# A change to a kernel

A Trainium2 kernel in raw Bass. Each change is traced through the code before it is run; then its result is given, and at the end why.

## The inputs

From the reference program:

~~~python
kernel_name = 'mk_adj_resnorm_d4_adj_r2_8eb38a'
~~~

The reference program's inputs, by name, type and shape:

~~~text
x: float32 [32, 256, 128]
adj: float32 [256, 256]
L0_gnn_W1: float32 [256, 128]
L0_gnn_b1: float32 [256]
L0_gnn_g1: float32 [256]
L0_gnn_be1: float32 [256]
L0_gnn_W2: float32 [128, 256]
L0_gnn_b2: float32 [128]
L0_gnn_g2: float32 [128]
L0_gnn_be2: float32 [128]
L1_gnn_Wg0: float32 [128, 128]
L1_gnn_bg0: float32 [128]
L1_gnn_Wg1: float32 [128, 128]
L1_gnn_bg1: float32 [128]
L1_gnn_Wih: float32 [4, 512, 128]
L1_gnn_Whh: float32 [4, 512, 128]
L1_gnn_bih: float32 [4, 512]
L1_gnn_bhh: float32 [4, 512]
L2_gnn_W: float32 [128, 384]
L3_gnn_W_lin: float32 [128, 128]
L3_gnn_W_val: float32 [128, 128]
L3_gnn_a: float32 [4, 32]
L3_gnn_W_out: float32 [128, 128]
L3_gnn_src: int32 [256]
L3_gnn_dst: int32 [256]
~~~

## The kernel

This version passes the check below. Parts that the changes do not touch are left out, as marked.

~~~python
from contextlib import ExitStack
import concourse.bass as bass
from concourse import mybir
F32 = mybir.dt.float32
BF16 = mybir.dt.bfloat16
I32 = mybir.dt.int32
ALU = mybir.AluOpType
ACT = mybir.ActivationFunctionType
AX_X = mybir.AxisListType.X
P = 128
EPS = 1e-5
LOG_EPS = 1e-8
NEG = -1e30
PAIR = 2
SLOPE = 0.2
def past(t, k):
    return not isinstance(t, int) or t >= k
def over(eng, total, lag, body, ahead=None, unroll=2):
    ahead = ahead or -(-(lag + 2) // unroll) * unroll
    for t in range(ahead):
        body(t, t % unroll, t // unroll)
    with eng.Fori(ahead // unroll, total // unroll) as k:
        for u in range(unroll):
            body(k * unroll + u, u, k)
    for t in range(total, total + lag):
        body(t, t % unroll, t // unroll)
def inside(t, total):
    return not isinstance(t, int) or 0 <= t < total
def older(t, u, k, lag, total, unroll=2):
    if isinstance(t, int):
        if not 0 <= t - lag < total:
            return None
        return t - lag, (t - lag) % unroll, (t - lag) // unroll
    return t - lag, (u - lag) % unroll, k + (u - lag) // unroll
def cols(t, n):
    return slice(t * n, (t + 1) * n) if isinstance(t, int) else bass.ds(t * n, n)
def build_program(nc, x_tok, x_feat, adj, adj_t, w1_t, w2_t, cols1, cols2, wg0, bg0, wg1, bg1,
                  wih_t, whh_t, bih, bhh, w_qkv, w_lin_t, w_val_t, a, w_out_t, src, dst, edge_cols, out):
    B, N, D = x_tok.shape
    H1 = w1_t.shape[1]
    HB = H1 // P
    NB = N // P
    TOK = B * N
    T = B // PAIR
    W = PAIR * N
    STEPS = wih_t.shape[0]
    HEADS, DH = a.shape
    E = src.shape[0]
    EB = E // P
    assert D == P and W == 512 and HEADS * DH == P and B * HEADS == P and E == N
    with ExitStack() as ctx:
        def sb(name, shape, dt=F32):
            return ctx.enter_context(nc.sbuf_tensor(name, shape, dt))
        def sem(name):
            return ctx.enter_context(nc.semaphore(name))
        bank = [ctx.enter_context(nc.psum_tensor(f"bank{i}", [P, 512], F32)) for i in range(8)]
        X = sb("X", [P, TOK])
        HID = sb("HID", [P, HB, TOK])
        HL = HID[:, 0, :]
        CELL = HID[:, 1, :]
        HST = HID[:, 1, TOK // 2:TOK]
        VV = HID[:, 0, :]
        O = sb("O", [P, TOK])
        w1 = sb("w1", [P, H1])
        w2 = sb("w2", [P, HB, D])
        wg = sb("wg", [P, 2, D])
# ... lines 67 to 72 left out
        wqkv = sb("wqkv", [P, 3 * D])
# ... lines 74 to 82 left out
        ident = sb("ident", [P, P])
        identb = sb("identb", [P, P], BF16)
        cent = sb("cent", [P, P])
        mean1 = sb("mean1", [P, P])
        ones = sb("ones", [P, P])
        mbias = sb("mbias", [P, NB, 2, N], BF16)
        hmask = sb("hmask", [P, HEADS])
        cst = sb("cst", [P, 4])
        deg = sb("deg", [P, 8])
        dinv = sb("dinv", [P, NB])
        ttr = sb("ttr", [P, N])
        ring = sb("ring", [P, 16, 512])
        st1 = sb("st1", [P, HB, T * 6])
        st2 = sb("st2", [P, T * 6])
        bn = sb("bn", [P, 3, 8])
# ... lines 98 to 117 left out
        same = ring[:, 2:5, :].rearrange("p a (b e) -> p (a b) e", b=2)
        ET = aht[:, 0, :].rearrange("p (e c) -> p e c", e=EB)
        AT = aht[:, 1, :].rearrange("p (e c) -> p e c", e=EB)
        den = sb("den", [P, 2, 8])
        dgs = sb("dgs", [P, 2, P])
        bst = sb("bst", [P, 2, 4, 6])
        mv = sb("mv", [P, 2, 4, 2])
        fin = sb("fin", [P, 2, 12])
        names = ["in_adj", "in_w1", "in_w2", "in_x", "in_w", "in_e", "pool_c", "setup_pe", "dch", "ach", "xa0", "xa1",
                 "agg_ready", "agg_copied", "hpre_ready", "h_stored", "stat1", "bn1", "relu_ready", "w2_done",
                 "o_stored", "stat2", "bn2", "tmp_ready"]
        for r in "123":
            names += [f"v{r}", f"cen{r}", f"sq{r}", f"var{r}", f"lg{r}", f"rs{r}", f"ln{r}"]
        names += ["xs_g", "y0_done", "y0_copied", "z0_done", "z0_copied", "y1_done", "y1_copied", "z1_done",
                  "z1_copied", "gates_ready", "gates_read", "prod", "c_done", "tc_ready", "h_done"]
        names += ["xs_a", "qkv", "q_c", "k_c", "v_c", "s_done", "mx", "ex", "rc", "nrm", "tp", "tp_c", "av", "av_c"]
        names += ["xs_e", "xqv", "xq_c", "xv_c", "z_done", "z_c", "lr", "e_done", "e_c",
                  "tr_e", "sm_e", "exd", "att", "tr_a", "at_c",
                  "xs_o", "vt", "vt_c", "yt", "yt_c", "o_pe", "bs", "nm", "aggr_on", "st3", "lgo", "rso", "o_fin", "out0", "out1"]
# ... lines 137 to 140 left out
        h_r = lambda u, j: ring[:, 2 + 2 * u + j, :]
        x_r = lambda u: ring[:, 6 + u, :].rearrange("p (b m f) -> p b m f", b=PAIR, m=NB)
        rows4 = lambda v: v.rearrange("p (q f) -> p q f", q=4)
        v_r = lambda u: ring[:, u, :]
        sq_r = lambda u: ring[:, 4 + u, :]
        xs_r = lambda u: ring[:, 8 + u, :]
        qm = lambda u, h: O[:, (4 * u + h) * 512:(4 * u + h + 1) * 512]
        kr = lambda u: O[:, (8 + u) * 512:(9 + u) * 512]
        vr = lambda u: O[:, (10 + u) * 512:(11 + u) * 512]
        pr = lambda u: O[:, (12 + u) * 512:(13 + u) * 512]
        pt = lambda u: O[:, (14 + u) * 512:(15 + u) * 512]
        QKV_AT = 4
        def unit(t, u, j, lag, total):
            back = 1 if j >= lag else 2
            if isinstance(t, int) and not 0 <= t - back < total:
                return None
            return t - back, (u - back) % 2, (j - lag) % 8
        def win(p, i, c):
            if p == 1:
                return HL[:, cols(c, 512)]
            if p == 3:
                v = HL[:, cols(c, 4 * N)].rearrange("f (b w) -> f b w", b=4)
                return v[:, :, i:3 * (N // 3):3]
            return HL[:, cols(c, 512 * p)].rearrange("f (w p) -> f w p", p=p)[:, :, i]
        LOOPS = []
# ... lines 166 to 173 left out
        def shaped(ap, p, width):
            ap = ap[:, 0:width]
            return ap.rearrange("f (b w) -> f b w", b=4) if p == 3 else ap
        N_E = 16 * (9 + HEADS)
        pool_steps = 0
        @block.sync
        def _(sp):
# ... lines 181 to 184 left out
            def load(t, u, k):
                if past(t, 2):
                    sp.wait_ge(s["agg_ready"], t - 1)
                src_ap = x_tok[t * PAIR:(t + 1) * PAIR] if isinstance(t, int) else x_tok[bass.ds(t * PAIR, PAIR)]
                for b in range(PAIR):
                    sp.dma_start(x_r(u)[:, b], src_ap[b].rearrange("(m p) f -> p m f", p=P)).then_inc(s[f"xa{u}"], 16)
            over(sp, T, 0, load)
            for d, v in ((w2[:, :, :], w2_t.rearrange("(b p) m -> p b m", p=P)),
                         (wg[:, 0, :], wg0), (wg[:, 1, :], wg1)):
                sp.dma_start(d, v).then_inc(s["in_w2"], 16)
            for c in range(4):
                sp.dma_start(X[:, c * TOK // 4:(c + 1) * TOK // 4],
                             x_feat[:, c * TOK // 4:(c + 1) * TOK // 4]).then_inc(s["in_x"], 16)
            for d, v in ((wih[:, :, :], wih_t.rearrange("s p g -> p s g")),
                         (whh[:, :, :], whh_t.rearrange("s p g -> p s g")),
                         (wqkv[:, :], w_qkv), (wlin[:, :], w_lin_t), (wval[:, :], w_val_t), (wout[:, :], w_out_t)):
                sp.dma_start(d, v).then_inc(s["in_w"], 16)
            def store(t, u, k):
                sp.wait_ge(s["o_fin"], t + 1)
                dst_ap = out[t * PAIR:(t + 1) * PAIR] if isinstance(t, int) else out[bass.ds(t * PAIR, PAIR)]
                for b in range(PAIR):
                    sp.dma_start(dst_ap[b].rearrange("(m p) f -> p m f", p=P),
                                 ring[:, 14 + u, :].rearrange("p (b m f) -> p b m f", b=PAIR, m=NB)[:, b])\
                        .then_inc(s[f"out{u}"], 16)
            over(sp, T, 0, store)
            for u in range(2):
                sp.wait_ge(s[f"out{u}"], 16 * PAIR * T // 2)
        @block.gpsimd
        def _(pool):
            nonlocal pool_steps
            n = 0
            def made(ins):
                nonlocal n
                n += 1
                ins.then_inc(s["pool_c"], 1)
                pool.wait_ge(s["pool_c"], n)
            for d, v in ((col1[:, :, :], cols1), (col2[:, :], cols2), (bi[:, :, :], bih), (bh[:, :, :], bhh),
                         (eci[:, :, :], edge_cols)):
                pool.dma_start(d, v).then_inc(s["in_e"], 16)
            for j, v in enumerate((bg0, bg1)):
                pool.dma_start(bgb[:, j, 0, :], v.rearrange("(a f) -> a f", a=1).to_broadcast([P, D]))\
# ... lines 226 to 235 left out
                                    pattern=[[-1, P]], channel_multiplier=1))
            made(pool.memset(ones[:, :], 1.0))
            made(pool.memset(mean1[:, :], 1.0 / D))
            made(pool.memset(hmask[:, :], 0.0))
            for h in range(HEADS):
                made(pool.memset(hmask[h * DH:(h + 1) * DH, h:h + 1], float(DH) ** -0.5))
            made(pool.memset(cst[:, 0:1], EPS))
            made(pool.memset(cst[:, 1:2], LOG_EPS))
            made(pool.iota(ioi[:, :], pattern=[[1, E]], base=0, channel_multiplier=0))
            made(pool.iota(ioci[:, :], pattern=[[P, EB]], base=0, channel_multiplier=1))
            pool_steps = n
            def copies(ln, slot_free, ready):
                def body(t, u, k):
                    pool.wait_ge(s[ln], t + 1)
                    if past(t, 2):
                        pool.wait_ge(s[slot_free], t - 1)
                    pool.tensor_copy(xs_r(u), X[:, cols(t, W)]).then_inc(s[ready], 1)
                over(pool, T, 0, body)
            copies("ln1", "y0_done", "xs_g")
            copies("ln2", "qkv", "xs_a")
            copies("ln3", "xqv", "xs_e")
            pool.wait_ge(s["xqv"], T)
            copies("ln3", "o_pe", "xs_o")
        at = {}
        @block.vector
        def _(dve):
            n = 0
            def link(ins, name=None):
                nonlocal n
                n += 1
                ins.then_inc(s["dch"], 1)
                dve.wait_ge(s["dch"], n)
                if name:
                    at[name] = n
# ... lines 270 to 311 left out
            def stats1(t, u, k):
                dve.wait_ge(s["h_stored"], t + 1)
                for j in range(HB):
                    ins = dve.bn_stats(st1[:, j, cols(t, 6)], HID[:, j, cols(t, W)])
                ins.then_inc(s["stat1"], 1)
            over(dve, T, 0, stats1)
            dve.wait_ge(s["stat1"], T)
# ... lines 319 to 324 left out
            link(dve.tensor_tensor(bn[:, 0:2, 6], bn[:, 0:2, 0], bn[:, 0:2, 4], ALU.mult))
            dve.tensor_tensor(bn[:, 0:2, 5], col1[:, 2, :], bn[:, 0:2, 6], ALU.subtract).then_inc(s["bn1"], 1)
            dve.wait_ge(s["setup_pe"], 2)
            for j in range(2):
# ... lines 329 to 338 left out
            def stats2(t, u, k):
                dve.wait_ge(s["o_stored"], t + 1)
                dve.bn_stats(st2[:, cols(t, 6)], O[:, cols(t, W)]).then_inc(s["stat2"], 1)
# ... lines 342 to 349 left out
            def norm(r, add):
                def body(t, u, k):
                    if inside(t, T):
                        if past(t, 4):
                            dve.wait_ge(s["cen" + r], t - 3)
                        add(t, u).then_inc(s["v" + r], 1)
                    old = older(t, u, k, 2, T, 4)
                    if old:
                        t2, u2, _ = old
                        dve.wait_ge(s["rs" + r], t2 + 1)
                        dve.tensor_tensor(X[:, cols(t2, W)], bank[u2][:, :], sq_r(u2), ALU.mult)\
                            .then_inc(s["ln" + r], 1)
                over(dve, T, 2, body, unroll=4)
            def add1(t, u):
                dve.tensor_scalar(v_r(u), O[:, cols(t, W)], bn[:, 2, 4:5], bn[:, 2, 5:6], ALU.mult, ALU.add)\
                    .then_inc(s["tmp_ready"], 1)
                dve.wait_ge(s["tmp_ready"], t + 1)
                return dve.tensor_tensor(v_r(u), v_r(u), X[:, cols(t, W)], ALU.add)
# ... lines 368 to 420 left out
            norm("2", lambda t, u: dve.tensor_tensor(v_r(u), X[:, cols(t, W)], HL[:, cols(t, W)], ALU.add))
            def attend(t, u, k):
                for j in range(8):
                    if j == QKV_AT and inside(t, T):
                        dve.wait_ge(s["qkv"], t + 1)
                        if past(t, 2):
                            dve.wait_ge(s["av"], 8 * (t - 1))
                        dve.tensor_copy(kr(u), bank[1][:, :]).then_inc(s["k_c"], 1)
                        dve.tensor_copy(vr(u), bank[2][:, :]).then_inc(s["v_c"], 1)
                    w = unit(t, u, j, 0, T)
                    if w:
                        t0, _, j0 = w
                        dve.wait_ge(s["s_done"], 8 * t0 + (j0 + 1))
                        dve.tensor_reduce(den[:, j0 % 2, 0:2], bank[3 + j0 % 2][:, :].rearrange("p (h n) -> p h n", h=2),
                                          AX_X, ALU.max, negate=True).then_inc(s["mx"], 1)
                    w = unit(t, u, j, 1, T)
                    if w:
                        t1, _, j1 = w
                        dve.wait_ge(s["ex"], 8 * t1 + (j1 + 1))
                        dve.reciprocal(den[:, j1 % 2, 4:6], den[:, j1 % 2, 2:4]).then_inc(s["rc"], 1)
                        dve.wait_ge(s["rc"], 8 * t1 + (j1 + 1))
                        for h in range(2):
                            ins = dve.tensor_scalar(pr(j1 % 2)[:, h * N:(h + 1) * N], pr(j1 % 2)[:, h * N:(h + 1) * N],
                                                    den[:, j1 % 2, 4 + h:5 + h], None, ALU.mult)
                        ins.then_inc(s["nrm"], 1)
                    if j == 3:
                        old = older(t, u, k, 2, T)
                        if old:
                            dve.wait_ge(s["av"], 8 * old[0] + 8)
                            dve.tensor_copy(HL[:, cols(old[0], W)], bank[7][:, :]).then_inc(s["av_c"], 1)
            over(dve, T, 2, attend, 4)
            dve.wait_ge(s["av_c"], T)
            norm("3", lambda t, u: dve.tensor_tensor(v_r(u), X[:, cols(t, W)], HL[:, cols(t, W)], ALU.add))
            def edges(t, u, k):
                if inside(t, T):
                    dve.wait_ge(s["xqv"], t + 1)
                    dve.tensor_copy(VV[:, cols(t, W)], bank[2 + u][:, :]).then_inc(s["xv_c"], 1)
                old = older(t, u, k, 1, T)
                if old:
                    t1, u1, _ = old
                    dve.wait_ge(s["z_c"], t1 + 1)
                    if past(t1, 2):
                        dve.wait_ge(s["e_done"], t1 - 1)
                    dve.tensor_tensor(ring[:, 14 + u1, :], bank[4 + u1][:, :], ring[:, 12 + u1, :], ALU.max)\
                        .then_inc(s["lr"], 1)
                old = older(t, u, k, 2, T)
                if old:
                    t2, u2, _ = old
                    dve.wait_ge(s["e_done"], t2 + 1)
                    dve.tensor_copy(ET[:, :, cols(t2, PAIR * HEADS)],
                                    bank[6 + u2][:, 0:EB * PAIR * HEADS].rearrange("p (e c) -> p e c", e=EB))\
                        .then_inc(s["e_c"], 1)
# ... lines 473 to 482 left out
            def scan(o, x, y, first, op0, op1, back):
                v = (lambda z: z[:, ::-1]) if back else (lambda z: z)
                return dve.tensor_tensor_scan(v(o), v(x), v(y), first, op0, op1)
# ... lines 486 to 537 left out
        def _(act):
            n = 0
            def link(ins):
                nonlocal n
                n += 1
                ins.then_inc(s["ach"], 1)
                act.wait_ge(s["ach"], n)
# ... lines 545 to 547 left out
            def agg(t, u, k):
                if inside(t, T):
                    act.wait_ge(s["agg_ready"], t + 1)
                    if past(t, 2):
                        act.wait_ge(s["hpre_ready"], t - 1)
                    act.activation(agg_t(u), bank[u][:, :], ACT.Copy).then_inc(s["agg_copied"], 1)
                old = older(t, u, k, 1, T)
                if old:
                    t1, u1, _ = old
                    act.wait_ge(s["hpre_ready"], t1 + 1)
                    for j in range(HB):
                        ins = act.activation(HID[:, j, cols(t1, W)], bank[2 + 2 * u1 + j][:, :], ACT.Identity,
                                             bias=col1[:, 0, j:j + 1])
                    ins.then_inc(s["h_stored"], 1)
            act.wait_ge(s["in_e"], N_E)
# ... lines 563 to 566 left out
            def layer2(t, u, k):
                if inside(t, T):
                    if past(t, 2):
                        act.wait_ge(s["w2_done"], t - 1)
                    for j in range(HB):
                        ins = act.activation(h_r(u, j), HID[:, j, cols(t, W)], ACT.Relu, scale=bn[:, j, 4:5],
                                             bias=bn[:, j, 5:6])
                    ins.then_inc(s["relu_ready"], 1)
                old = older(t, u, k, 1, T)
# ... lines 576 to 583 left out
            def norm(r):
                def body(t, u, k):
                    if inside(t, T):
                        act.wait_ge(s["cen" + r], t + 1)
                        if past(t, 4):
                            act.wait_ge(s["ln" + r], t - 3)
                        act.activation(sq_r(u), bank[u][:, :], ACT.Square).then_inc(s["sq" + r], 1)
                    old = older(t, u, k, 1, T, 4)
                    if old:
                        t1, u1, _ = old
                        act.wait_ge(s["var" + r], t1 + 1)
                        act.activation(sq_r(u1), bank[4 + u1][:, :], ACT.Ln, bias=cst[:, 0:1])\
                            .then_inc(s["lg" + r], 1)
                        act.wait_ge(s["lg" + r], t1 + 1)
                        act.activation(sq_r(u1), sq_r(u1), ACT.Exp, scale=-0.5).then_inc(s["rs" + r], 1)
                over(act, T, 1, body, unroll=4)
# ... lines 600 to 640 left out
            norm("2")
            def attend(t, u, k):
                for j in range(8):
                    if j == QKV_AT and inside(t, T):
                        act.wait_ge(s["qkv"], t + 1)
                        if past(t, 2):
                            act.wait_ge(s["s_done"], 8 * (t - 1))
                        for h in range(HEADS):
                            ins = act.activation(qm(u, h), bank[0][:, :], ACT.Copy, scale=hmask[:, h:h + 1])
                        ins.then_inc(s["q_c"], 1)
                    w = unit(t, u, j, 0, T)
                    if w:
                        t0, _, j0 = w
                        act.wait_ge(s["mx"], 8 * t0 + (j0 + 1))
                        if j0 >= 2 or past(t0, 1):
                            act.wait_ge(s["tp"], 8 * t0 + (j0 - 1))
                        for h in range(2):
                            ins = act.activation(pr(j0 % 2)[:, h * N:(h + 1) * N],
                                                 bank[3 + j0 % 2][:, h * N:(h + 1) * N], ACT.Exp,
                                                 bias=den[:, j0 % 2, h:h + 1], accum_out=den[:, j0 % 2, 2 + h:3 + h])
                        ins.then_inc(s["ex"], 1)
                    w = unit(t, u, j, 2, T)
                    if w:
                        t2, _, j2 = w
                        act.wait_ge(s["tp"], 8 * t2 + (j2 + 1))
                        if j2 >= 2 or past(t2, 1):
                            act.wait_ge(s["av"], 8 * t2 + (j2 - 1))
                        act.activation(pt(j2 % 2), bank[5 + j2 % 2][:, :], ACT.Copy).then_inc(s["tp_c"], 1)
            over(act, T, 2, attend, 4)
            norm("3")
            def edges(t, u, k):
                if inside(t, T):
                    act.wait_ge(s["xqv"], t + 1)
                    if past(t, 2):
                        act.wait_ge(s["z_done"], t - 1)
                    act.activation(ring[:, 10 + u, :], bank[u][:, :], ACT.Copy).then_inc(s["xq_c"], 1)
                old = older(t, u, k, 1, T)
                if old:
                    t1, u1, _ = old
                    act.wait_ge(s["z_done"], t1 + 1)
                    act.activation(ring[:, 12 + u1, :], bank[4 + u1][:, :], ACT.Copy, scale=SLOPE)\
                        .then_inc(s["z_c"], 1)
# ... lines 683 to 702 left out
        def _(pe):
            def mm(o, l, r, first=True, last=True):
                return pe.matmul(o, l, r, start=first, stop=last)
# ... lines 706 to 740 left out
            def layer2(t, u, k):
                if inside(t, T):
                    pe.wait_ge(s["relu_ready"], t + 1)
                    if past(t, 2):
                        pe.wait_ge(s["o_stored"], t - 1)
                    for j in range(HB):
                        ins = mm(bank[u][:, :], w2[:, j, :], h_r(u, j), j == 0, j == HB - 1)
                    ins.then_inc(s["w2_done"], 1)
            over(pe, T, 0, layer2)
            def norm(r):
                def body(t, u, k):
                    if inside(t, T):
                        pe.wait_ge(s["v" + r], t + 1)
                        if past(t, 4):
                            pe.wait_ge(s["ln" + r], t - 3)
                        mm(bank[u][:, :], cent[:, :], v_r(u)).then_inc(s["cen" + r], 1)
                    old = older(t, u, k, 1, T, 4)
                    if old:
                        t1, u1, _ = old
                        pe.wait_ge(s["sq" + r], t1 + 1)
                        if past(t1, 4):
                            pe.wait_ge(s["lg" + r], t1 - 3)
                        mm(bank[4 + u1][:, :], mean1[:, :], sq_r(u1)).then_inc(s["var" + r], 1)
                over(pe, T, 1, body, 8, unroll=4)
# ... lines 765 to 845 left out
            norm("2")
            def attend(t, u, k):
                for j in range(8):
                    if j == QKV_AT and inside(t, T):
                        pe.wait_ge(s["xs_a"], t + 1)
                        if past(t, 1):
                            pe.wait_ge(s["q_c"], t)
                            pe.wait_ge(s["k_c"], t)
                            pe.wait_ge(s["v_c"], t)
                        mm(bank[0][:, :], wqkv[:, 0:D], xs_r(u))
                        mm(bank[1][:, :], wqkv[:, D:2 * D], xs_r(u))
                        for q in range(4):
                            ins = mm(bank[2][:, q * P:(q + 1) * P], xs_r(u)[:, q * P:(q + 1) * P], wqkv[:, 2 * D:3 * D])
                        ins.then_inc(s["qkv"], 1)
                    w = unit(t, u, j, 0, T)
                    if w:
                        t0, u0, j0 = w
                        b, r, hp = j0 // 4, j0 // 2 % 2, j0 % 2
                        if j0 == 0:
                            pe.wait_ge(s["q_c"], t0 + 1)
                            pe.wait_ge(s["k_c"], t0 + 1)
                            pe.wait_ge(s["v_c"], t0 + 1)
                        if j0 >= 2 or past(t0, 1):
                            pe.wait_ge(s["ex"], 8 * t0 + (j0 - 1))
                        o = bank[3 + j0 % 2]
                        mm(o[:, :], identb[:, :], mbias[:, r].rearrange("p a n -> p (a n)"), True, False)
                        for h in range(2):
                            ins = mm(o[:, h * N:(h + 1) * N], qm(u0, 2 * hp + h)[:, b * N + r * P:b * N + (r + 1) * P],
                                     kr(u0)[:, b * N:(b + 1) * N], False, h == 1)
                        ins.then_inc(s["s_done"], 1)
                    w = unit(t, u, j, 2, T)
                    if w:
                        t2, u2, j2 = w
                        pe.wait_ge(s["nrm"], 8 * t2 + (j2 + 1))
                        if j2 >= 2 or past(t2, 1):
                            pe.wait_ge(s["tp_c"], 8 * t2 + (j2 - 1))
                        for q in range(4):
                            ins = pe.transpose(bank[5 + j2 % 2][:, q * P:(q + 1) * P],
                                               pr(j2 % 2)[:, q * P:(q + 1) * P], ident[:, :])
                        ins.then_inc(s["tp"], 1)
                    w = unit(t, u, j, 3, T)
                    if w:
                        t3, u3, j3 = w
                        b, r, hp = j3 // 4, j3 // 2 % 2, j3 % 2
                        pe.wait_ge(s["tp_c"], 8 * t3 + (j3 + 1))
                        if j3 == 0 and past(t3, 1):
                            pe.wait_ge(s["av_c"], t3)
                        for h in range(2):
                            c = DH * (2 * hp + h)
                            for m in range(NB):
                                ins = mm(bank[7][c:c + DH, b * N + r * P:b * N + (r + 1) * P],
                                         vr(u3)[:, (b * NB + m) * D + c:(b * NB + m) * D + c + DH],
                                         pt(j3 % 2)[:, (h * NB + m) * P:(h * NB + m + 1) * P], m == 0, m == NB - 1)
                        ins.then_inc(s["av"], 1)
            pe.wait_ge(s["ln2"], T)
            over(pe, T, 2, attend, 4)
            pe.wait_ge(s["tp_c"], 8 * T)
            norm("3")
            def edges(t, u, k):
                if inside(t, T):
                    pe.wait_ge(s["xs_e"], t + 1)
                    if past(t, 2):
                        pe.wait_ge(s["xq_c"], t - 1)
                        pe.wait_ge(s["xv_c"], t - 1)
                    for q in range(4):
                        mm(bank[u][:, q * P:(q + 1) * P], xs_r(u)[:, q * P:(q + 1) * P], wlin[:, :])
                    for q in range(4):
                        ins = mm(bank[2 + u][:, q * P:(q + 1) * P], xs_r(u)[:, q * P:(q + 1) * P], wval[:, :])
                    ins.then_inc(s["xqv"], 1)
                old = older(t, u, k, 1, T)
                if old:
                    t1, u1, _ = old
                    pe.wait_ge(s["xq_c"], t1 + 1)
                    if past(t1, 2):
                        pe.wait_ge(s["lr"], t1 - 1)
                    for b in range(PAIR):
                        for m in range(NB):
                            ins = mm(bank[4 + u1][:, b * E:(b + 1) * E],
                                     ring[:, 10 + u1, (b * NB + m) * P:(b * NB + m + 1) * P],
                                     sum1[:, m, :], m == 0, m == NB - 1)
                    ins.then_inc(s["z_done"], 1)
                old = older(t, u, k, 2, T)
                if old:
                    t2, u2, _ = old
                    pe.wait_ge(s["lr"], t2 + 1)
                    if past(t2, 2):
                        pe.wait_ge(s["e_c"], t2 - 1)
                    for e in range(EB):
                        for b in range(PAIR):
                            c = (e * PAIR + b) * HEADS
                            ins = mm(bank[6 + u2][:, c:c + HEADS],
                                     ring[:, 14 + u2, b * E + e * P:b * E + (e + 1) * P], abd[:, :])
                    ins.then_inc(s["e_done"], 1)
# ... lines 939 to 985 left out
def kernel(**inputs):
# ... lines 987 to 1010 left out
    for name, v in laid.items():
        arrays["in_" + name] = np.ascontiguousarray(v)
        aps[name] = nc.dram_tensor("in_" + name, v.shape, mybir.dt.from_np(v.dtype), kind="ExternalInput").ap()
    aps["out"] = nc.dram_tensor("out_x", x.shape, F32, kind="ExternalOutput").ap()
# ... lines 1015 to 1018 left out
~~~

## The check

Each version is built for the chip and then run in the instruction-level simulator with its race detector on. The run must end, and the outputs must be finite and agree with the reference within bounds. A version can fail by a data race, a semaphore race, a deadlock, NaN or inf, wrong values, a read of memory that it has not written, or a refusal by the build. The simulator fills memory that was never written with NaN and refuses most reads of bytes that still belong to an earlier tile.

## Change 1, to the kernel above

~~~diff
--- before.py
+++ after.py
@@ -2,6 +2,7 @@
 import concourse.bass as bass
 from concourse import mybir
 F32 = mybir.dt.float32
+F32R = mybir.dt.float32r
 BF16 = mybir.dt.bfloat16
 I32 = mybir.dt.int32
 ALU = mybir.AluOpType
@@ -55,12 +56,8 @@
             return ctx.enter_context(nc.semaphore(name))
         bank = [ctx.enter_context(nc.psum_tensor(f"bank{i}", [P, 512], F32)) for i in range(8)]
         X = sb("X", [P, TOK])
-        HID = sb("HID", [P, HB, TOK])
-        HL = HID[:, 0, :]
-        CELL = HID[:, 1, :]
-        HST = HID[:, 1, TOK // 2:TOK]
-        VV = HID[:, 0, :]
-        O = sb("O", [P, TOK])
+        HL = sb("HL", [P, TOK])
+        VV = HL
         w1 = sb("w1", [P, H1])
         w2 = sb("w2", [P, HB, D])
         wg = sb("wg", [P, 2, D])
@@ -86,7 +83,6 @@
         mean1 = sb("mean1", [P, P])
         ones = sb("ones", [P, P])
         mbias = sb("mbias", [P, NB, 2, N], BF16)
-        hmask = sb("hmask", [P, HEADS])
         cst = sb("cst", [P, 4])
         deg = sb("deg", [P, 8])
         dinv = sb("dinv", [P, NB])
@@ -118,11 +114,19 @@
         same = ring[:, 2:5, :].rearrange("p a (b e) -> p (a b) e", b=2)
         ET = aht[:, 0, :].rearrange("p (e c) -> p e c", e=EB)
         AT = aht[:, 1, :].rearrange("p (e c) -> p e c", e=EB)
-        den = sb("den", [P, 2, 8])
+        den = sb("den", [P, 8, 6])
         dgs = sb("dgs", [P, 2, P])
         bst = sb("bst", [P, 2, 4, 6])
         mv = sb("mv", [P, 2, 4, 2])
         fin = sb("fin", [P, 2, 12])
+        with ExitStack() as first:
+            H1B = first.enter_context(nc.sbuf_tensor("H1B", [P, TOK], F32))
+            O = first.enter_context(nc.sbuf_tensor("O", [P, TOK], F32))
+        HID = (HL, H1B)
+        CELL = H1B[:, :]
+        HST = H1B[:, TOK // 2:TOK]
+        stk = sb("stk", [P, 2, 2, HEADS, 512], F32R)
+        spl = sb("spl", [P, 2, 4, 512], F32R)
         names = ["in_adj", "in_w1", "in_w2", "in_x", "in_w", "in_e", "pool_c", "setup_pe", "dch", "ach", "xa0", "xa1",
                  "agg_ready", "agg_copied", "hpre_ready", "h_stored", "stat1", "bn1", "relu_ready", "w2_done",
                  "o_stored", "stat2", "bn2", "tmp_ready"]
@@ -130,7 +134,8 @@
             names += [f"v{r}", f"cen{r}", f"sq{r}", f"var{r}", f"lg{r}", f"rs{r}", f"ln{r}"]
         names += ["xs_g", "y0_done", "y0_copied", "z0_done", "z0_copied", "y1_done", "y1_copied", "z1_done",
                   "z1_copied", "gates_ready", "gates_read", "prod", "c_done", "tc_ready", "h_done"]
-        names += ["xs_a", "qkv", "q_c", "k_c", "v_c", "s_done", "mx", "ex", "rc", "nrm", "tp", "tp_c", "av", "av_c"]
+        names += ["xs_a", "q_pe", "k_pe", "v_pe", "q_hi", "k_hi", "q_lo", "k_lo", "v_c", "stk00", "stk01", "stk10", "stk11", "s_done",
+                  "mx", "ex", "tp", "tp_c", "av", "rc", "nrm", "ot", "ot_c"]
         names += ["xs_e", "xqv", "xq_c", "xv_c", "z_done", "z_c", "lr", "e_done", "e_c",
                   "tr_e", "sm_e", "exd", "att", "tr_a", "at_c",
                   "xs_o", "vt", "vt_c", "yt", "yt_c", "o_pe", "bs", "nm", "aggr_on", "st3", "lgo", "rso", "o_fin", "out0", "out1"]
@@ -144,12 +149,11 @@
         v_r = lambda u: ring[:, u, :]
         sq_r = lambda u: ring[:, 4 + u, :]
         xs_r = lambda u: ring[:, 8 + u, :]
-        qm = lambda u, h: O[:, (4 * u + h) * 512:(4 * u + h + 1) * 512]
-        kr = lambda u: O[:, (8 + u) * 512:(9 + u) * 512]
-        vr = lambda u: O[:, (10 + u) * 512:(11 + u) * 512]
-        pr = lambda u: O[:, (12 + u) * 512:(13 + u) * 512]
-        pt = lambda u: O[:, (14 + u) * 512:(15 + u) * 512]
-        QKV_AT = 4
+        pr = lambda j: ring[:, j % 4, :]
+        pt = lambda j: ring[:, 4 + j % 4, :]
+        vr = lambda u: ring[:, 10 + u, :]
+        aw = lambda u: ring[:, 12 + u, :]
+        Q_AT, K_AT, V_AT, V_COPY_AT, OT_AT, OT_COPY_AT = 0, 1, 3, 4, 5, 6
         def unit(t, u, j, lag, total):
             back = 1 if j >= lag else 2
             if isinstance(t, int) and not 0 <= t - back < total:
@@ -199,6 +203,17 @@
                          (whh[:, :, :], whh_t.rearrange("s p g -> p s g")),
                          (wqkv[:, :], w_qkv), (wlin[:, :], w_lin_t), (wval[:, :], w_val_t), (wout[:, :], w_out_t)):
                 sp.dma_start(d, v).then_inc(s["in_w"], 16)
+            def stack(t, u, k):
+                for name in ("q_hi", "k_hi", "q_lo", "k_lo"):
+                    sp.wait_ge(s[name], t + 1)
+                for h in range(HEADS):
+                    if h % 2 == 0 and past(t, 2):
+                        sp.wait_ge(s["s_done"], 8 * t + (4 * (h // 2) - 12))
+                    for r, (q, w) in enumerate(((0, 2), (0, 3), (1, 2), (1, 3))):
+                        sp.dma_start(stk[r * DH:(r + 1) * DH, u, :, h, :].bitcast(F32),
+                                     spl[h * DH:(h + 1) * DH, u, q:w + 1:w - q, :].bitcast(F32))\
+                            .then_inc(s[f"stk{h // 2}{u}"], 16)
+            over(sp, T, 0, stack)
             def store(t, u, k):
                 sp.wait_ge(s["o_fin"], t + 1)
                 dst_ap = out[t * PAIR:(t + 1) * PAIR] if isinstance(t, int) else out[bass.ds(t * PAIR, PAIR)]
@@ -236,9 +251,6 @@
                                     pattern=[[-1, P]], channel_multiplier=1))
             made(pool.memset(ones[:, :], 1.0))
             made(pool.memset(mean1[:, :], 1.0 / D))
-            made(pool.memset(hmask[:, :], 0.0))
-            for h in range(HEADS):
-                made(pool.memset(hmask[h * DH:(h + 1) * DH, h:h + 1], float(DH) ** -0.5))
             made(pool.memset(cst[:, 0:1], EPS))
             made(pool.memset(cst[:, 1:2], LOG_EPS))
             made(pool.iota(ioi[:, :], pattern=[[1, E]], base=0, channel_multiplier=0))
@@ -252,7 +264,7 @@
                     pool.tensor_copy(xs_r(u), X[:, cols(t, W)]).then_inc(s[ready], 1)
                 over(pool, T, 0, body)
             copies("ln1", "y0_done", "xs_g")
-            copies("ln2", "qkv", "xs_a")
+            copies("ln2", "v_pe", "xs_a")
             copies("ln3", "xqv", "xs_e")
             pool.wait_ge(s["xqv"], T)
             copies("ln3", "o_pe", "xs_o")
@@ -312,7 +324,7 @@
             def stats1(t, u, k):
                 dve.wait_ge(s["h_stored"], t + 1)
                 for j in range(HB):
-                    ins = dve.bn_stats(st1[:, j, cols(t, 6)], HID[:, j, cols(t, W)])
+                    ins = dve.bn_stats(st1[:, j, cols(t, 6)], HID[j][:, cols(t, W)])
                 ins.then_inc(s["stat1"], 1)
             over(dve, T, 0, stats1)
             dve.wait_ge(s["stat1"], T)
@@ -421,35 +433,47 @@
             norm("2", lambda t, u: dve.tensor_tensor(v_r(u), X[:, cols(t, W)], HL[:, cols(t, W)], ALU.add))
             def attend(t, u, k):
                 for j in range(8):
-                    if j == QKV_AT and inside(t, T):
-                        dve.wait_ge(s["qkv"], t + 1)
-                        if past(t, 2):
-                            dve.wait_ge(s["av"], 8 * (t - 1))
-                        dve.tensor_copy(kr(u), bank[1][:, :]).then_inc(s["k_c"], 1)
-                        dve.tensor_copy(vr(u), bank[2][:, :]).then_inc(s["v_c"], 1)
+                    for at_j, pe_done, hi, lo, x, scale in ((Q_AT, "q_pe", "q_hi", "q_lo", 0, DH ** -0.5),
+                                                            (K_AT, "k_pe", "k_hi", "k_lo", 1, 1.0)):
+                        if j == at_j and inside(t, T):
+                            dve.wait_ge(s[pe_done], t + 1)
+                            dve.wait_ge(s[hi], t + 1)
+                            if past(t, 2):
+                                for g in range(2):
+                                    dve.wait_ge(s[f"stk{g}{u}"], k * 128)
+                            dve.scalar_tensor_tensor(spl[:, u, 2 * x + 1, :], bank[x][:, :], scale,
+                                                     spl[:, u, 2 * x, :].bitcast(F32), ALU.mult, ALU.subtract)\
+                                .then_inc(s[lo], 1)
                     w = unit(t, u, j, 0, T)
                     if w:
                         t0, _, j0 = w
                         dve.wait_ge(s["s_done"], 8 * t0 + (j0 + 1))
-                        dve.tensor_reduce(den[:, j0 % 2, 0:2], bank[3 + j0 % 2][:, :].rearrange("p (h n) -> p h n", h=2),
+                        dve.tensor_reduce(den[:, j0, 0:2], bank[3 + j0 % 2][:, :].rearrange("p (h n) -> p h n", h=2),
                                           AX_X, ALU.max, negate=True).then_inc(s["mx"], 1)
-                    w = unit(t, u, j, 1, T)
+                    w = unit(t, u, j, 4, T)
                     if w:
-                        t1, _, j1 = w
-                        dve.wait_ge(s["ex"], 8 * t1 + (j1 + 1))
-                        dve.reciprocal(den[:, j1 % 2, 4:6], den[:, j1 % 2, 2:4]).then_inc(s["rc"], 1)
-                        dve.wait_ge(s["rc"], 8 * t1 + (j1 + 1))
-                        for h in range(2):
-                            ins = dve.tensor_scalar(pr(j1 % 2)[:, h * N:(h + 1) * N], pr(j1 % 2)[:, h * N:(h + 1) * N],
-                                                    den[:, j1 % 2, 4 + h:5 + h], None, ALU.mult)
-                        ins.then_inc(s["nrm"], 1)
-                    if j == 3:
+                        t4, u4, j4 = w
+                        hp, q = j4 // 4, j4 % 4
+                        dve.wait_ge(s["av"], 8 * t4 + (j4 + 1))
+                        dve.reciprocal(den[:, j4, 4:6], den[:, j4, 2:4]).then_inc(s["rc"], 1)
+                        dve.wait_ge(s["rc"], 8 * t4 + (j4 + 1))
+                        c = q * P + hp * 2 * DH
+                        dve.tensor_tensor(aw(u4)[:, c:c + 2 * DH].rearrange("p (h d) -> p h d", d=DH),
+                                          bank[7 - 5 * (j4 % 2)][:, c:c + 2 * DH].rearrange("p (h d) -> p h d", d=DH),
+                                          den[:, j4, 4:6].rearrange("p (h o) -> p h o", o=1).to_broadcast([P, 2, DH]),
+                                          ALU.mult).then_inc(s["nrm"], 1)
+                    if j == V_COPY_AT and inside(t, T):
+                        dve.wait_ge(s["v_pe"], t + 1)
+                        if past(t, 2):
+                            dve.wait_ge(s["av"], 8 * (t - 1))
+                        dve.tensor_copy(vr(u), bank[0][:, :]).then_inc(s["v_c"], 1)
+                    if j == OT_COPY_AT:
                         old = older(t, u, k, 2, T)
                         if old:
-                            dve.wait_ge(s["av"], 8 * old[0] + 8)
-                            dve.tensor_copy(HL[:, cols(old[0], W)], bank[7][:, :]).then_inc(s["av_c"], 1)
+                            dve.wait_ge(s["ot"], old[0] + 1)
+                            dve.tensor_copy(HL[:, cols(old[0], W)], bank[1][:, :]).then_inc(s["ot_c"], 1)
             over(dve, T, 2, attend, 4)
-            dve.wait_ge(s["av_c"], T)
+            dve.wait_ge(s["ot_c"], T)
             norm("3", lambda t, u: dve.tensor_tensor(v_r(u), X[:, cols(t, W)], HL[:, cols(t, W)], ALU.add))
             def edges(t, u, k):
                 if inside(t, T):
@@ -556,7 +580,7 @@
                     t1, u1, _ = old
                     act.wait_ge(s["hpre_ready"], t1 + 1)
                     for j in range(HB):
-                        ins = act.activation(HID[:, j, cols(t1, W)], bank[2 + 2 * u1 + j][:, :], ACT.Identity,
+                        ins = act.activation(HID[j][:, cols(t1, W)], bank[2 + 2 * u1 + j][:, :], ACT.Identity,
                                              bias=col1[:, 0, j:j + 1])
                     ins.then_inc(s["h_stored"], 1)
             act.wait_ge(s["in_e"], N_E)
@@ -569,7 +593,7 @@
                     if past(t, 2):
                         act.wait_ge(s["w2_done"], t - 1)
                     for j in range(HB):
-                        ins = act.activation(h_r(u, j), HID[:, j, cols(t, W)], ACT.Relu, scale=bn[:, j, 4:5],
+                        ins = act.activation(h_r(u, j), HID[j][:, cols(t, W)], ACT.Relu, scale=bn[:, j, 4:5],
                                              bias=bn[:, j, 5:6])
                     ins.then_inc(s["relu_ready"], 1)
                 old = older(t, u, k, 1, T)
@@ -641,31 +665,33 @@
             norm("2")
             def attend(t, u, k):
                 for j in range(8):
-                    if j == QKV_AT and inside(t, T):
-                        act.wait_ge(s["qkv"], t + 1)
-                        if past(t, 2):
-                            act.wait_ge(s["s_done"], 8 * (t - 1))
-                        for h in range(HEADS):
-                            ins = act.activation(qm(u, h), bank[0][:, :], ACT.Copy, scale=hmask[:, h:h + 1])
-                        ins.then_inc(s["q_c"], 1)
+                    for at_j, pe_done, hi, x, scale in ((Q_AT, "q_pe", "q_hi", 0, DH ** -0.5),
+                                                        (K_AT, "k_pe", "k_hi", 1, 1.0)):
+                        if j == at_j and inside(t, T):
+                            act.wait_ge(s[pe_done], t + 1)
+                            if past(t, 2):
+                                for g in range(2):
+                                    act.wait_ge(s[f"stk{g}{u}"], k * 128)
+                            act.activation(spl[:, u, 2 * x, :], bank[x][:, :], ACT.Copy, scale=scale)\
+                                .then_inc(s[hi], 1)
                     w = unit(t, u, j, 0, T)
                     if w:
                         t0, _, j0 = w
                         act.wait_ge(s["mx"], 8 * t0 + (j0 + 1))
-                        if j0 >= 2 or past(t0, 1):
-                            act.wait_ge(s["tp"], 8 * t0 + (j0 - 1))
+                        if j0 >= 4 or past(t0, 1):
+                            act.wait_ge(s["tp"], 8 * t0 + (j0 - 3))
                         for h in range(2):
-                            ins = act.activation(pr(j0 % 2)[:, h * N:(h + 1) * N],
+                            ins = act.activation(pr(j0)[:, h * N:(h + 1) * N],
                                                  bank[3 + j0 % 2][:, h * N:(h + 1) * N], ACT.Exp,
-                                                 bias=den[:, j0 % 2, h:h + 1], accum_out=den[:, j0 % 2, 2 + h:3 + h])
+                                                 bias=den[:, j0, h:h + 1], accum_out=den[:, j0, 2 + h:3 + h])
                         ins.then_inc(s["ex"], 1)
                     w = unit(t, u, j, 2, T)
                     if w:
                         t2, _, j2 = w
                         act.wait_ge(s["tp"], 8 * t2 + (j2 + 1))
-                        if j2 >= 2 or past(t2, 1):
-                            act.wait_ge(s["av"], 8 * t2 + (j2 - 1))
-                        act.activation(pt(j2 % 2), bank[5 + j2 % 2][:, :], ACT.Copy).then_inc(s["tp_c"], 1)
+                        if j2 >= 4 or past(t2, 1):
+                            act.wait_ge(s["av"], 8 * t2 + (j2 - 3))
+                        act.activation(pt(j2), bank[5 + j2 % 2][:, :], ACT.Copy).then_inc(s["tp_c"], 1)
             over(act, T, 2, attend, 4)
             norm("3")
             def edges(t, u, k):
@@ -846,60 +872,76 @@
             norm("2")
             def attend(t, u, k):
                 for j in range(8):
-                    if j == QKV_AT and inside(t, T):
-                        pe.wait_ge(s["xs_a"], t + 1)
-                        if past(t, 1):
-                            pe.wait_ge(s["q_c"], t)
-                            pe.wait_ge(s["k_c"], t)
-                            pe.wait_ge(s["v_c"], t)
-                        mm(bank[0][:, :], wqkv[:, 0:D], xs_r(u))
-                        mm(bank[1][:, :], wqkv[:, D:2 * D], xs_r(u))
+                    for at_j, x, done in ((Q_AT, 0, "q_pe"), (K_AT, 1, "k_pe")):
+                        if j == at_j and inside(t, T):
+                            pe.wait_ge(s["xs_a"], t + 1)
+                            if x == 0 and past(t, 1):
+                                pe.wait_ge(s["v_c"], t)
+                            if x == 1 and past(t, 3):
+                                pe.wait_ge(s["ot_c"], t - 2)
+                            mm(bank[x][:, :], wqkv[:, x * D:(x + 1) * D], xs_r(u)).then_inc(s[done], 1)
+                    if j == V_AT and inside(t, T):
+                        for name in ("q_hi", "q_lo"):
+                            pe.wait_ge(s[name], t + 1)
                         for q in range(4):
-                            ins = mm(bank[2][:, q * P:(q + 1) * P], xs_r(u)[:, q * P:(q + 1) * P], wqkv[:, 2 * D:3 * D])
-                        ins.then_inc(s["qkv"], 1)
+                            ins = mm(bank[0][:, q * P:(q + 1) * P], xs_r(u)[:, q * P:(q + 1) * P], wqkv[:, 2 * D:3 * D])
+                        ins.then_inc(s["v_pe"], 1)
                     w = unit(t, u, j, 0, T)
                     if w:
                         t0, u0, j0 = w
-                        b, r, hp = j0 // 4, j0 // 2 % 2, j0 % 2
-                        if j0 == 0:
-                            pe.wait_ge(s["q_c"], t0 + 1)
-                            pe.wait_ge(s["k_c"], t0 + 1)
-                            pe.wait_ge(s["v_c"], t0 + 1)
+                        k0 = (u - 1) // 2 + k
+                        hp, b, r = j0 // 4, j0 // 2 % 2, j0 % 2
+                        if j0 % 4 == 0:
+                            pe.wait_ge(s[f"stk{hp}{u0}"], k0 * 128 + 128)
                         if j0 >= 2 or past(t0, 1):
                             pe.wait_ge(s["ex"], 8 * t0 + (j0 - 1))
                         o = bank[3 + j0 % 2]
                         mm(o[:, :], identb[:, :], mbias[:, r].rearrange("p a n -> p (a n)"), True, False)
                         for h in range(2):
-                            ins = mm(o[:, h * N:(h + 1) * N], qm(u0, 2 * hp + h)[:, b * N + r * P:b * N + (r + 1) * P],
-                                     kr(u0)[:, b * N:(b + 1) * N], False, h == 1)
+                            ins = mm(o[:, h * N:(h + 1) * N], stk[:, u0, 0, 2 * hp + h, b * N + r * P:b * N + (r + 1) * P],
+                                     stk[:, u0, 1, 2 * hp + h, b * N:(b + 1) * N], False, h == 1)
                         ins.then_inc(s["s_done"], 1)
                     w = unit(t, u, j, 2, T)
                     if w:
                         t2, u2, j2 = w
-                        pe.wait_ge(s["nrm"], 8 * t2 + (j2 + 1))
+                        pe.wait_ge(s["ex"], 8 * t2 + (j2 + 1))
                         if j2 >= 2 or past(t2, 1):
                             pe.wait_ge(s["tp_c"], 8 * t2 + (j2 - 1))
                         for q in range(4):
                             ins = pe.transpose(bank[5 + j2 % 2][:, q * P:(q + 1) * P],
-                                               pr(j2 % 2)[:, q * P:(q + 1) * P], ident[:, :])
+                                               pr(j2)[:, q * P:(q + 1) * P], ident[:, :])
                         ins.then_inc(s["tp"], 1)
                     w = unit(t, u, j, 3, T)
                     if w:
                         t3, u3, j3 = w
-                        b, r, hp = j3 // 4, j3 // 2 % 2, j3 % 2
+                        hp, b, r = j3 // 4, j3 // 2 % 2, j3 % 2
                         pe.wait_ge(s["tp_c"], 8 * t3 + (j3 + 1))
-                        if j3 == 0 and past(t3, 1):
-                            pe.wait_ge(s["av_c"], t3)
+                        if j3 == 0:
+                            pe.wait_ge(s["v_c"], t3 + 1)
+                        if j3 >= 2 or past(t3, 1):
+                            pe.wait_ge(s["nrm"], 8 * t3 + (j3 - 1))
                         for h in range(2):
                             c = DH * (2 * hp + h)
                             for m in range(NB):
-                                ins = mm(bank[7][c:c + DH, b * N + r * P:b * N + (r + 1) * P],
-                                         vr(u3)[:, (b * NB + m) * D + c:(b * NB + m) * D + c + DH],
-                                         pt(j3 % 2)[:, (h * NB + m) * P:(h * NB + m + 1) * P], m == 0, m == NB - 1)
+                                ins = mm(bank[7 - 5 * (j3 % 2)][:, (2 * b + r) * P + c:(2 * b + r) * P + c + DH],
+                                         pt(j3)[:, (h * NB + m) * P:(h * NB + m + 1) * P],
+                                         vr(u3)[:, (b * NB + m) * D + c:(b * NB + m) * D + c + DH], m == 0, m == NB - 1)
                         ins.then_inc(s["av"], 1)
+                    if j == OT_AT:
+                        old = older(t, u, k, 2, T)
+                        if old:
+                            t2, u2, _ = old
+                            pe.wait_ge(s["nrm"], 8 * t2 + 8)
+                            if inside(t, T):
+                                for name in ("k_hi", "k_lo"):
+                                    pe.wait_ge(s[name], t + 1)
+                            for q in range(4):
+                                ins = pe.transpose(bank[1][:, q * P:(q + 1) * P], aw(u2)[:, q * P:(q + 1) * P],
+                                                   ident[:, :])
+                            ins.then_inc(s["ot"], 1)
             pe.wait_ge(s["ln2"], T)
             over(pe, T, 2, attend, 4)
-            pe.wait_ge(s["tp_c"], 8 * T)
+            pe.wait_ge(s["ot_c"], T)
             norm("3")
             def edges(t, u, k):
                 if inside(t, T):
~~~

### Trace

1. The diff, in order.
- `F32R` is a new dtype name.
- `HID` becomes the pair `(HL, H1B)`. `HL` is its own tensor and `VV = HL`.
- `hmask` and its memsets go. `den` becomes [P,8,6].
- `H1B` and `O` live in an inner stack that closes. `stk` and `spl` are allocated after it.
- Semaphores are renamed and `stk{g}{u}` are added. `pr`, `pt` and `vr` move to ring slots 0-3, 4-7 and 10-11, and `aw` takes 12-13.
- SP gets `stack`. Pool's slot-free semaphore becomes `v_pe`.
- DVE, ACT and PE `attend` are rewritten: split Q/K, late normalisation, `av` in banks 7/2, `ot` in bank 1.

2. Shapes. `W == 512` with PAIR 2 gives N=256. Four heads give DH=32, B=32, T=16 and TOK=8192. `H1B` and `O` take 32 KiB each. `stk` takes 2·2·4·512·4 = 32 KiB and `spl` takes 16 KiB, so both fit the released 64 KiB. `den` grows by 128 B and `hmask` returns 16 B. Growth is small.

3. Does overlay destroy live data? `H1B` serves `CELL`/`HST` and layer 1, and `O` serves norm 1. The first `spl` write is ACT's after `q_pe`, which PE issues after `pe.wait_ge(s["ln2"], T)`. The old attention code already overwrote all 16·512 columns of `O`. `CELL` belongs to the LSTM, whose lines are left out, but norm 2 reads only X and `HL`. The first `stk` DMA waits `q_hi` and is later still. No conflict is visible.

4. Is the stacking right? `spl` planes are Qhi, Qlo, Khi, Klo. The slices `q:w+1:w-q` are 0:3:2, 0:4:3, 1:3:1 and 1:4:2, giving (0,2), (0,3), (1,2), (1,3). The four 32-row blocks contract to (Qhi+Qlo)(Khi+Klo). Each DMA is [32,2,512] on both sides. Both sides are bitcast to F32, so SP does no cast, which the Trainium skill's DMA page reserves for GpSimd. DVE computes `bank*scale - hi` with one PSUM input, and ACT uses the same scale. The values hold.

5. Stack semaphore counts. Each `stk{g}{u}` gets 2 heads·4·16 = 128 per trip. At t=1, `k0 = (1-1)//2+0 = 0` and PE waits stk00 for 128. At t=2, k0 = -1+1 = 0 and it waits stk01 for 128. At t=16, k0=7 and it waits for 1024, the eighth trip of parity 1. Could a later trip's increments fill an earlier wait? DMA for t0+2 waits `s_done` 8t0+4 (group 0) or 8t0+8 (group 1), after PE passed those waits. ACT and DVE wait k·128 before giving the q and k signals that SP needs. Every wait is at a full total and the next trip's increments on its semaphore are ordered after it, so the skill's warning about shared DMA counts is met.

6. WAR on `stk` and `spl`. At t=2, group 0 waits s_done 4, units 0-3 of pair 0, exactly heads 0-1, since `hp = j0 // 4`. Group 1 waits 8. `spl` slot u is rewritten only after both groups' DMAs of t-2 complete, on ACT and on DVE.

7. Bank 0. Q(t) at j=0 waits v_c t. V(t) at j=3 waits q_hi and q_lo t+1. DVE's q_lo waits q_hi, so ACT and DVE never read the bank together. Closed.

8. Bank 1. K(t) waits `ot_c` t-2 only from t=3. Is K(1) free to overwrite K(0)? At t=1, j=0, S(0,0) waits stk00 for 128, and SP issued those DMAs after k_hi and k_lo reached 1. K(2) is held the same way by stk01. OT(t-2) at j=5 waits k_hi and k_lo t+1. At t=16 and 17 there is no K and hence no `ot_c` wait. Does OT(14) at t=16 overwrite OT(13) while it is being copied? It waits `nrm` 8·14+8=120. DVE does nrm(14,7) at t=16, j=3, behind OT_COPY(13) at t=15, j=6. VectorE is strict FIFO by the skill's tensor engine page, and that increment comes from an engine instruction behind the copy. The same holds at t=17 with nrm 128. Closed.

9. Banks 2 and 7. Even units use 7 and odd units use 2. PE waits nrm 8t3+(j3-1), the previous unit of that bank. DVE reads at `av` 8t4+j4+1, while PE may run one unit ahead only in the other bank. Each 32-column group finishes both m matmuls before the next starts, so the zero-region clear harms no open sum. Output [128,32] matches lhsT `pt` [128,128] and rhs `vr` [128,32]. Column (2b+r)·P+c equals DVE's q·P+hp·64 with q=j4%4.

10. Banks 3-6. S(j) waits ex of j-2. ACT's exp waits `mx`, so it follows DVE's read. Transposes wait `ex` for pr and tp_c of j-2 for the bank. Nothing is open.

11. Ring and `den`. `pr(j)` waits tp of j-4 and `pt(j)` waits av of j-4, matching four slots. `vr(u)` waits av 8(t-1), all of t-2. `aw(u)` for t4 starts at DVE step t4+1, j=4, after OT_COPY(t4-2) at step t4, j=6, which waited `ot`. `den[:, j]` accumulators for t0 are written after `mx(t0,j)`, and DVE's reciprocal for t0-1 precedes that in DVE order: step t0, j+4, or step t0+1, j-4. The reciprocal reads after `av`, which follows `ex`. The multiply waits `rc`, closing the same-engine read-after-write.

12. Deadlock? Take middle step t. PE j=0 needs v_c(t-1) and stk(t-1), both produced from step t-1. PE j=3 needs q_lo(t) from DVE j=0. PE j=5 needs nrm(t-1,0), DVE j=4, whose inputs are av(t-1,0) from PE j=3 and s_done from PE j=4. DVE V_COPY at j=4 needs av(t-2,7), PE j=2, and v_pe(t), PE j=3. OT at j=5 needs nrm(t-2,7), DVE j=3. SP's stack(t-1) group 1 needs s_done 8(t-2), finished in PE step t-2. No cycle appears.

13. Exit and neighbours. PE's `av` waits cover all tp_c, OT waits nrm 128, and then ot_c T. Norm 3 therefore finds banks 0-7 drained. DVE writes `v_r` over `pr` after av. ACT writes `sq_r` over `pt` only after `cen3`. Pool's xs slot waits v_pe, the last of the Q, K and V reads. Edges write slots 10-15 after norm 3.

14. Layout. `aw` block (2b+r) is [tokens, D]. Its transpose gives [D, tokens] at column b·N+r·P, which norm 3 expects in `HL`. The late 1/sum multiply uses the row's own `den`, a per-partition value now that rows are partitions.

15. Weighing. No fault found. The riskiest new access is OT into bank 1 in the two tail steps, closed by `pe.wait_ge(s["nrm"], 8 * t2 + 8)`. The `stk` DMA reuse is closed by the `s_done` wait. Residual risk is the builder's attitude to float32r operands written through an F32 bitcast, on which the Trainium skill does not say, and the left-out lines. The forecast is a pass.

Verdict before the run: it passes the check (chance of passing: 82 in 100).

### Result

The version passed the check.

## Why change 1 passed

A near version failed with a semaphore race:

~~~text
SemaphoreRace: SP (I-143) increments semaphore 170:stk1 from 128 to 144 and is not ordered after PE (I-5093)'s wait for it >= 128, which can be met by SP (I-123) (incremented it to 16), SP (I-124) (incremented it to 32), SP (I-125) (incremented it to 48), SP (I-126) (incremented it to 64), SP (I-127) (incremented it to 80), SP (I-128) (incremented it to 96), SP (I-129) (incremented it to 112), SP (I-130) (incremented it to 128) and also by SP (I-124) (incremented it to 32), SP (I-125) (incremented it to 48), SP (I-126) (incremented it to 64), SP (I-127) (incremented it to 80), SP (I-128) (incremented it to 96), SP (I-129) (incremented it to 112), SP (I-130) (incremented it to 128) and this u [cut]
~~~

From that version to this one:

~~~diff
--- before.py
+++ after.py
@@ -135,5 +135,5 @@
         names += ["xs_g", "y0_done", "y0_copied", "z0_done", "z0_copied", "y1_done", "y1_copied", "z1_done",
                   "z1_copied", "gates_ready", "gates_read", "prod", "c_done", "tc_ready", "h_done"]
-        names += ["xs_a", "q_pe", "k_pe", "v_pe", "q_hi", "k_hi", "q_lo", "k_lo", "v_c", "stk0", "stk1", "s_done",
+        names += ["xs_a", "q_pe", "k_pe", "v_pe", "q_hi", "k_hi", "q_lo", "k_lo", "v_c", "stk00", "stk01", "stk10", "stk11", "s_done",
                   "mx", "ex", "tp", "tp_c", "av", "rc", "nrm", "ot", "ot_c"]
         names += ["xs_e", "xqv", "xq_c", "xv_c", "z_done", "z_c", "lr", "e_done", "e_c",
@@ -213,5 +213,5 @@
                         sp.dma_start(stk[r * DH:(r + 1) * DH, u, :, h, :].bitcast(F32),
                                      spl[h * DH:(h + 1) * DH, u, q:w + 1:w - q, :].bitcast(F32))\
-                            .then_inc(s[f"stk{h // 2}"], 16)
+                            .then_inc(s[f"stk{h // 2}{u}"], 16)
             over(sp, T, 0, stack)
             def store(t, u, k):
@@ -441,5 +441,5 @@
                             if past(t, 2):
                                 for g in range(2):
-                                    dve.wait_ge(s[f"stk{g}"], 128 * t - 128)
+                                    dve.wait_ge(s[f"stk{g}{u}"], k * 128)
                             dve.scalar_tensor_tensor(spl[:, u, 2 * x + 1, :], bank[x][:, :], scale,
                                                      spl[:, u, 2 * x, :].bitcast(F32), ALU.mult, ALU.subtract)\
@@ -672,5 +672,5 @@
                             if past(t, 2):
                                 for g in range(2):
-                                    act.wait_ge(s[f"stk{g}"], 128 * t - 128)
+                                    act.wait_ge(s[f"stk{g}{u}"], k * 128)
                             act.activation(spl[:, u, 2 * x, :], bank[x][:, :], ACT.Copy, scale=scale)\
                                 .then_inc(s[hi], 1)
@@ -890,7 +890,8 @@
                     if w:
                         t0, u0, j0 = w
+                        k0 = (u - 1) // 2 + k
                         hp, b, r = j0 // 4, j0 // 2 % 2, j0 % 2
                         if j0 % 4 == 0:
-                            pe.wait_ge(s[f"stk{hp}"], 128 * t0 + 128)
+                            pe.wait_ge(s[f"stk{hp}{u0}"], k0 * 128 + 128)
                         if j0 >= 2 or past(t0, 1):
                             pe.wait_ge(s["ex"], 8 * t0 + (j0 - 1))
~~~

The riskiest spot is the counting of the stack DMAs. Each `stack` trip adds 2·4·16 = 128 to a group's semaphore.

In the near version both trip parities shared `stk1`. Trip 1 has no `s_done` wait because `past(t, 2)` is false. Its signals `q_hi`, `k_hi`, `q_lo` and `k_lo` follow PE's Q and K matmuls at t=1, j=0 and j=1. PE's group-1 wait for trip 0 comes only at j=4. So trip 1 could raise `stk1` from 128 to 144. That is I-143: the eight DMAs I-123 to I-130 are trip 0's whole 128 for group 1, so the next increment in SP's order belongs to trip 1. The message lists alternative sets of DMAs that reach 128, so trip 0's first DMA could still be missing.

Here `.then_inc(s[f"stk{h // 2}{u}"], 16)` sends trip 1 to `stk11`. The next user of `stk10` is trip 2, whose group 1 waits `s_done` for 16 + 4 - 12 = 8, which PE reaches only after its `stk10` wait. Group 0 waits for 4, after PE's `stk00` wait. ACT and DVE wait for `k * 128` before giving the signals that trip 2 needs, and `k0` makes PE's target follow its own parity.

The deciding rule is in the message: an increment beyond a wait's target, which could stand in for one that the wait is meant to cover, must be ordered after that wait or after the increments that it counted. The Trainium skill's DMA page supports it, asking for one semaphore per in-flight slot.

The trace in hindsight. The forecast was right. Step 5 decided it: 128 per trip and parity, k0 = 0 at t=1 and at t=2, 1024 at t=16, and reuse at t0+2 gated by `s_done` 8t0+4 or 8t0+8. All recount correctly. Step 8's bank 1 argument, with `nrm` 120 and 128 in the two tail steps, also holds. Step 3 rested partly on left-out LSTM lines for `CELL` and `HST`; the remark on `O` says nothing about `H1B`. The pass settles the doubts about that overlay, in the simulator, and about float32r written through an F32 bitcast, in the build. A run on a chip is not run.

To carry over. When a change lets DMAs of two trips be in flight, check for each wait whether the next trip's increments to that same semaphore are ordered after it or after the increments that it counts. If they are ordered after neither, give each in-flight slot its own semaphore and recompute every wait target per slot.
